# A change to a kernel

A Trainium2 kernel in Tile. Each change is traced through the code before it is run; then its result is given, and at the end why.

## The inputs

From the reference program:

~~~python
kernel_name = 'mk_sandwich_d1_jaxref_r4_8b3aa0'
~~~

The reference program's inputs, by name, type and shape:

~~~text
L0_attn_x: float32 [4, 1024, 256]
L0_attn_Wq: float32 [256, 256]
L0_attn_bq: float32 [256]
L0_attn_Wk: float32 [256, 256]
L0_attn_bk: float32 [256]
L0_attn_Wv: float32 [256, 256]
L0_attn_bv: float32 [256]
L0_attn_Wp: float32 [256, 256]
L0_attn_bp: float32 [256]
L0_ffn_w1_w: float32 [1024, 256]
L0_ffn_w1_s: float32 [1024]
L0_ffn_w2_w: float32 [1024, 256]
L0_ffn_w2_s: float32 [1024]
L0_ffn_h1_w: float32 [1024, 1024]
L0_ffn_h1_s: float32 [1024]
L0_ffn_h2_w: float32 [1024, 1024]
L0_ffn_h2_s: float32 [1024]
L0_ffn_w3_w: float32 [256, 1024]
L0_ffn_w3_s: float32 [256]
~~~

## The kernel

This version passes the check below. Parts that the changes do not touch are left out, as marked.

~~~python
from contextlib import ExitStack
import concourse.bass as bass
import concourse.tile as tile
from concourse import mybir
from concourse._compat import with_exitstack
from concourse.masks import make_identity
F32 = mybir.dt.float32
F32R = mybir.dt.float32r
I32 = mybir.dt.int32
AF = mybir.ActivationFunctionType
# ... lines 11 to 16 stand in the diff
@with_exitstack
def sandwich_kernel(
    ctx: ExitStack,
    tc: tile.TileContext,
    x: bass.AP,
    wqT: bass.AP,
    bq: bass.AP,
    wkT: bass.AP,
    bk: bass.AP,
    wvT: bass.AP,
    bv: bass.AP,
    wpT: bass.AP,
    bp: bass.AP,
    w1T: bass.AP,
    s1: bass.AP,
    w2T: bass.AP,
    s2: bass.AP,
    h1T: bass.AP,
    sh1: bass.AP,
    h2T: bass.AP,
    sh2: bass.AP,
    w3T: bass.AP,
    s3: bass.AP,
    out: bass.AP,
):
    nc = tc.nc
    B, T, C = x.shape
    F = w1T.shape[1]
    KC = C // P
    NF = F // P
    DH = C // HEADS
    NG = HEADS // 4
    NT = T // P
    NQ = T // 512
    SCALE = DH ** -0.5
    assert DH == 16 and T == 1024 and C == 256
    const = ctx.enter_context(tc.tile_pool(name="const", bufs=1))
    small = ctx.enter_context(tc.tile_pool(name="small", bufs=4))
    x_sb = const.tile([P, B, NT, C], F32, tag="x", name="x_sb")
    def load_x(b, sl):
        nc.sync.dma_start(x_sb[:, b, sl, :], x[b].rearrange("(n p) c -> p n c", p=P)[:, sl, :])
    for i in range(2):
        load_x(0, bass.ts(i, NT // 2))
    ident = const.tile([P, P], F32, tag="ident", name="ident")
    make_identity(nc, ident)
    s1_sb = const.tile([P, NF], F32, tag="s1", name="s1_sb")
    s2_sb = const.tile([P, NF], F32, tag="s2", name="s2_sb")
    sh1_sb = const.tile([P, NF], F32, tag="sh1", name="sh1_sb")
    sh2_sb = const.tile([P, NF], F32, tag="sh2", name="sh2_sb")
    s3_bc = const.tile([P, C], F32, tag="s3", name="s3_bc")
    w1_sb = const.tile([P, KC, F], F32R, tag="w1", name="w1_sb")
    w2_sb = const.tile([P, KC, F], F32R, tag="w2", name="w2_sb")
    h1a_sb = const.tile([P, NF // 2, F], F32R, tag="h1a", name="h1a_sb")
    fxnT_sb = [
        const.tile([P, KC, 512], F32R, tag=f"fxnT{i}", name=f"fxnT{i}_sb") for i in range(2)
    ]
    flag_sb = const.tile([1, 1], I32, tag="flag", name="flag_sb")
    wp_sb = const.tile([P, KC, C], F32, tag="wp", name="wp_sb")
    bz_bc = const.tile([P, C], F32, tag="bz", name="bz_bc")
    yT_last = const.tile([P, KC, 512], F32, tag="yTl", name="yT_last")
    row_ones_t = const.tile([1, P], F32, tag="row_ones_t", name="row_ones_t")
    nc.vector.memset(row_ones_t, 1.0)
    mhalf = const.tile([P, NT], F32, tag="mhalf", name="mhalf")
    nc.gpsimd.memset(mhalf, -0.5)
    def rstd(var, n, tag):
        ve = small.tile([P, n], F32, tag=f"ve{n}", name=f"ve_{tag}")
        nc.gpsimd.tensor_scalar(ve, var, EPS, None, ALU.add)
        rs = small.tile([P, n], F32, tag=f"rsp{n}", name=f"rsp_{tag}")
        nc.gpsimd.tensor_tensor(rs, ve, mhalf[:, :n], ALU.pow)
        return rs
    def stats(zs, tag):
        n = len(zs)
        mv = small.tile([P, n, 2], F32, tag=f"mvp{n}", name=f"mvp_{tag}")
        for i, z in enumerate(zs):
            st = small.tile([P, 6], F32, tag="bnst", name=f"bnstp_{tag}_{i}")
            nc.vector.bn_stats(st, z)
            nc.vector.bn_aggr(mv[:, i, :], st)
        return mv, rstd(mv[:, :, 1], n, tag)
# ... lines 95 to 103 stand in the diff
        bq_sb = ac.tile([P, KC], F32, tag="bq", name="bq_sb")
        bk_sb = ac.tile([P, KC], F32, tag="bk", name="bk_sb")
        avg = ac.tile([P, P], F32, tag="avg", name="avg")
        nc.vector.memset(avg, 1.0 / C)
        row_ones = ac.tile([P, 1], F32, tag="row_ones", name="row_ones")
        nc.vector.memset(row_ones, 1.0)
        ones_r = ac.tile([P, P], F32R, tag="ones_r", name="ones_r")
        nc.vector.tensor_scalar(ones_r, ident, 0.0, 1.0, ALU.mult, ALU.add)
        negmax = ac.tile([P, 4, 4, 32], F32, tag="negmax", name="negmax")
        nc.gpsimd.memset(negmax, 0.0)
        a2 = actx.enter_context(tc.tile_pool(name="a2", bufs=2))
        a3 = actx.enter_context(tc.tile_pool(name="a3", bufs=5))
        raw_w = {}
        for name, w in (("q", wqT), ("k", wkT), ("v", wvT), ("p", wpT)):
            raw_w[name] = a3.tile([P, 2, KC, C], F32, tag="e", name=f"raw_{name}")
            nc.scalar.dma_start(raw_w[name][:, 0], w.rearrange("(k p) o -> p k o", p=P))
        bv_cols = a3.tile([P, KC + 1, P], F32, tag="e", name="bv_cols", padded_shape=[P, 8, P])
        for dst, src in ((bq_sb, bq), (bk_sb, bk), (bv_cols[:, KC, 0:KC], bv)):
            nc.scalar.dma_start(dst, src)
        nc.scalar.dma_start(bz_bc, bp.partition_broadcast(P))
        warm = ac.tile([P, 1], F32, tag="warm", name="warm")
        nc.scalar.activation(warm, row_ones, AF.Exp)
        alpha_of = {}
# ... lines 127 to 141 stand in the diff
            nc.vector.tensor_add(sgn, w, sgn)
            for i in range(KC):
                nc.vector.tensor_mul(dst[:, i, :], sgn[:, i, :], alpha[:, :C])
        def projection_bias():
# ... lines 146 to 158 stand in the diff
            nc.sync.dma_start(s3_bc, s3.partition_broadcast(P))
        LEAD = 2
        STEPS = NT
        BLOCKS = B * NG * NQ
        total = BLOCKS * STEPS
# ... lines 164 to 173 stand in the diff
            def measure(half):
                tiles = range(half * NT // 2, (half + 1) * NT // 2)
                mv_of[half] = stats([x_sb[:, b, n, :] for n in tiles], f"x{b}_{half}")
            def norm(half, engine):
                mv, rs = mv_of.pop(half)
                xn = a2.tile([P, NT // 2, C], F32, tag="xn", name=f"xn_{b}_{half}")
                for i in range(NT // 2):
                    engine.tensor_scalar(
                        xn[:, i, :], x_sb[:, b, half * NT // 2 + i, :], mv[:, i, 0:1],
                        rs[:, i : i + 1], ALU.subtract, ALU.mult,
                    )
                xn_of[half] = xn
# ... lines 186 to 214 stand in the diff
                measure(h)
                norm(h, nc.gpsimd)
            return (
                [lambda h=h: ahead(h) for h in range(2)],
                [lambda h=h, k=k: turn(h, k) for h in range(2) for k in range(KC)],
                [lambda m=m: value(m) for m in range(NT // 2)],
            )
        def group_jobs(grp):
            b, c = divmod(grp, KC)
            def part(is_q, j, engine=nc.gpsimd):
                w, tag = (wq_sb, "q") if is_q else (wk_sb, "k")
                if j == 0:
                    pieces_of[grp, is_q] = [
# ... lines 228 to 244 stand in the diff
            if grp == 0:
                return part
            return [lambda i=i, j=j: part(i, j) for i in (True, False) for j in range(NQ)]
        def spread(u, queues=(nc.sync,)):
            grp, i = divmod(u, 2)
            q_of[u] = [
                a2.tile([P, T], F32R, tag=f"qs{n}", name=f"qs{n}_{u}") for n in range(2)
            ]
            k_of[u] = a2.tile([P, T], F32R, tag="ks", name=f"ks_{u}")
            for g in (2, 3, 0, 1):
                rows = slice(64 * i + 16 * g, 64 * i + 16 * g + 16)
                for half in range(2):
                    to = slice(32 * g + 16 * half, 32 * g + 16 * half + 16)
                    for dst, src in (
                        (q_of[u][0], pieces_of[grp, True][0]),
                        (q_of[u][1], pieces_of[grp, True][1]),
                        (k_of[u], pieces_of[grp, False][half]),
                    ):
                        queue = queues[half % len(queues)]
                        queue.dma_start(dst[to, :].bitcast(F32), src[rows, :].bitcast(F32))
# ... lines 265 to 282 stand in the diff
                z = z_of[b, half]
                mv, rs = stats([z[:, i, :] for i in range(NT // 2)], f"z{b}_{half}")
                for i in range(NT // 2):
                    n = half * NT // 2 + i
                    nc.gpsimd.tensor_scalar(
                        z[:, i, :], z[:, i, :], mv[:, i, 0:1], rs[:, i : i + 1],
                        ALU.subtract, ALU.mult,
                    )
                    nc.gpsimd.tensor_add(x_sb[:, b, n, :], x_sb[:, b, n, :], z[:, i, :])
            return [lambda m=m: project(m) for m in range(2)] + [finish]
        def middle_input():
            st = {}
            def norm():
                tiles = [x_sb[:, 0, i, :] for i in range(4)]
                mv, rs = stats(tiles, "m0")
                st["xn"] = a2.tile([P, NT // 2, C], F32, tag="xn", name="xn_m0")
                for i, t in enumerate(tiles):
                    nc.gpsimd.tensor_scalar(
                        st["xn"][:, i, :], t, mv[:, i, 0:1], rs[:, i : i + 1],
# ... lines 302 to 335 stand in the diff
            nc.vector.tensor_tensor(full, nm[:, :, 0, :], nm[:, :, 1, :], ALU.min)
            high = small.tile([P, 4, 4], F32R, tag="nmhigh", name=f"nmhigh_{blk}")
            nc.vector.tensor_copy(high, full)
# ... lines 339 to 353 stand in the diff
            rows = slice(32 * g, 32 * g + 32)
            if n < 2:
# ... lines 356 to 367 stand in the diff
                    y_of[blk][32 * g : 32 * g + 32, cols],
                    v_of[b][:, n, :, :].rearrange("p h d -> p (h d)")[
                        :, bass.ds((4 * g4 + g) * (DH + 1), 32)
                    ],
                    e_of[s][g // 2][:, g % 2, cols],
# ... lines 373 to 378 stand in the diff
            if g4 == 0:
                yT_of[b, qb] = (
# ... lines 381 to 388 stand in the diff
                yn[:, :, 0:DH], yt[:, :, 0:DH],
                r.unsqueeze(2).to_broadcast([P, 16, DH]), ALU.mult,
            )
            yq = yt.rearrange("p c f -> p (c f)")
            nc.vector.transpose(yq, yn.rearrange("p c f -> p (c f)"))
            for g in range(4):
# ... lines 395 to 402 stand in the diff
            at = b * NG * NQ * STEPS + first
# ... lines 404 to 423 stand in the diff
            place((total - 16 + k, 1), lambda k=k, turn=turn: turn(k))
        for b in range(1, B):
            place((40 * b - 39, 0), lambda b=b: load_x(b, slice(0, NT)))
        raw_of = {}
        bits = ac.tile([P, 512], I32, tag="bits", name="bits")
        nc.gpsimd.memset(bits, 0)
        def weight_jobs():
            loads, stay, pass_by = [], [], []
            for dst, src in ((w1_sb, w1T), (w2_sb, w2T), (h1a_sb, h1T[0 : F // 2, :])):
                sv = src.rearrange("(k p) o -> p k o", p=P)
                for k in range(0, sv.shape[1], 2):
                    loads.append(
                        lambda to=dst[:, k : k + 2, :], frm=sv[:, k : k + 2, :]:
                        nc.gpsimd.dma_start(to, frm)
                    )
                for k in range(sv.shape[1]):
                    stay += [dst[:, k, bass.ts(j, 512)] for j in range(F // 512)]
            for src in (h1T[F // 2 : F, :], h2T, w3T):
                sv = src.rearrange("(k p) o -> p k o", p=P)
                width = min(512, sv.shape[2])
                n = 512 // width
                for k in range(0, sv.shape[1], n):
                    pass_by += [
                        sv[:, k : k + n, bass.ts(j, width)] for j in range(sv.shape[2] // width)
                    ]
            def gather(w):
                nc.vector.tensor_tensor(bits, bits, w.bitcast(I32), ALU.bitwise_or)
            def load(i):
                if i < len(pass_by):
                    raw_of[i] = a2.tile([P, 512], F32, tag="wraw", name=f"wraw_{i}", bufs=1)
                    nc.sync.dma_start(
                        raw_of[i].rearrange("p (k o) -> p k o", o=pass_by[i].shape[2]), pass_by[i]
                    )
            def take(i):
                gather(raw_of.pop(i))
                load(i + 1)
            def decide():
                nc.vector.tensor_scalar(bits, bits, 0xFFF, None, ALU.bitwise_and)
# ... lines 462 to 470 stand in the diff
                + [lambda i=i: take(i) for i in range(len(pass_by))]
                + [decide]
            )
# ... lines 474 to 481 stand in the diff
        measure, norm, turn, value = batch_jobs(0)
        part = group_jobs(0)
        magnitudes("q")
        magnitudes("k")
        nc.vector.tensor_scalar(bq_sb, bq_sb, SCALE, None, ALU.mult)
        measure(0)
        measure(1)
        norm(0, nc.vector)
        binarize("q", wq_sb)
        for k in range(KC):
            turn(0, k)
        part(True, 0)
        norm(1, nc.vector)
        for k in range(KC):
            turn(1, k)
        binarize("k", wk_sb)
        part(True, 1, nc.vector)
        part(False, 0, nc.vector)
        part(False, 1, nc.vector)
        magnitudes("v")
        spread(0, (nc.sync, nc.scalar))
        binarize("v", wv_sb)
        place((first, 0), lambda: magnitudes("p"))
        place((first + 1, 0), lambda: binarize("p", wp_sb))
        place((first + 2, 0), projection_bias)
        for m in range(NT // 2):
            place((first + 3 + m, 0), lambda m=m: value(m))
        place((4, 0), load_scales)
        for s in range(first, total + 2):
            a = s - first
            second = 0 <= s < total
# ... lines 513 to 542 stand in the diff
        nc.scalar.activation(warm, row_ones, AF.Silu)
    def mlp(tag, low_too):
        with ExitStack() as fctx:
            def pool(name, bufs, **space):
                return fctx.enter_context(
                    tc.tile_pool(name=name + tag, bufs=bufs, reuse_waits="tile", **space)
                )
            fw = pool("fw", 1)
            f2 = pool("f2", 2)
            fctx.enter_context(tc.manual_schedule())
            ps_f = pool("ps_f", 5, space=PSUM)
            ps_o = pool("ps_o", 3, space=PSUM)
            blocks = B * T // 512
            per_batch = T // 512
            h1b_sb = fw.tile([P, NF // 2, F], F32R, tag="h1b", name="h1b_sb" + tag)
            h2_sb = fw.tile([P, NF, F], F32R, tag="h2", name="h2_sb" + tag)
            w3_sb = fw.tile([P, NF, C], F32R, tag="w3", name="w3_sb" + tag)
            w1_w, w2_w, h1_w, h2_w, w3_w = (
                (w1_sb,), (w2_sb,), (h1a_sb, h1b_sb), (h2_sb,), (w3_sb,)
            )
            def rows(w, k):
                n = w[0].shape[1]
                return w[k // n][:, k % n, :]
            def half_k(name, dtype=F32):
                return f2.tile([P, 512], dtype, tag="t", name=name, bufs=4)
            def pair_c(name):
                return f2.tile([P, 2, C], F32, tag="z", name=name)
            def fetch(raw, wT, ks, cols):
                raw = raw.rearrange("p (k o) -> p k o", o=cols.stop - cols.start)
                n = ks.stop - ks.start
                nc.sync.dma_start(
                    raw[:, :n, :], wT.rearrange("(k p) o -> p k o", p=P)[:, ks, cols]
                )
                return raw[:, :n, :]
            for dst, wT, parts in (
                (h1b_sb, h1T[F // 2 : F, :], 2), (h2_sb, h2T, 4), (w3_sb, w3T, 1)
            ):
                n = dst.shape[1] // parts
                for i in range(parts):
                    ks = bass.ts(i, n)
                    nc.gpsimd.dma_start(
                        dst[:, ks, :], wT.rearrange("(k p) o -> p k o", p=P)[:, ks, :]
                    )
            if low_too:
                for w in (w1_w, w2_w, h1_w, h2_w, w3_w):
                    for t in w:
                        for k in range(t.shape[1]):
                            nc.vector.tensor_copy(t[:, k, :], t[:, k, :].bitcast(F32))
            def low_piece(w, wT, ks, cols, name):
                raw = fetch(half_k("raw_" + name), wT, ks, cols)
                lo = half_k("low_" + name, F32R).rearrange(
                    "p (k o) -> p k o", o=cols.stop - cols.start
                )[:, : ks.stop - ks.start, :]
                for k in range(ks.start, ks.stop):
                    i = k - ks.start
                    nc.vector.tensor_sub(
                        lo[:, i, :], raw[:, i, :], rows(w, k)[:, cols].bitcast(F32)
                    )
                return lo
            def split(hi, lo, full):
                nc.vector.tensor_copy(hi, full)
                nc.vector.tensor_sub(lo, full, hi.bitcast(F32))
            def pieces(name):
                return [
                    f2.tile([P, NF, 512], F32R, tag=f"h{i}", name=f"{name}_{i}") for i in range(2)
                ]
            def tokens(blk, i):
                b, j = divmod(blk, per_batch)
                return x_sb[:, b, 4 * j + i, :]
            def products(w, wT, src, cs, name, done):
                n_k = len(w) * w[0].shape[1]
                out = {}
                def run(c, ks):
                    if c not in out:
                        out[c] = ps_f.tile([P, 512], F32, tag="f", name=f"{name}_{c}")
                    cols = slice(P * c, P * c + P)
                    lo = None
                    for k in ks:
                        if low_too and k % 4 == 0:
                            lo = low_piece(
                                w, wT, slice(k, min(k + 4, n_k)), cols, f"{name}_{c}_{k}"
                            )
                        ws = [rows(w, k)[:, cols]] + ([lo[:, k % 4, :]] if low_too else [])
                        for i, wk in enumerate(ws):
# ... lines 627 to 635 left out
                for c in cs:
                    run(c, range(n_k - 2, n_k) if c in head else range(n_k))
                    done(c, out.pop(c))
            xn_of, xnT_of_blk = {}, {}
            warm2 = f2.tile([P, 1], F32, tag="warm", name="warm" + tag, bufs=1)
            def norm(blk):
                mv, rs = stats([tokens(blk, i) for i in range(4)], f"f{tag}{blk}")
                xn_of[blk] = [pair_c(f"fxn{tag}_{blk}_{i}") for i in range(2)]
                for i in range(4):
                    nc.gpsimd.tensor_scalar(
                        xn_of[blk][i // 2][:, i % 2, :], tokens(blk, i), mv[:, i, 0:1],
                        rs[:, i : i + 1], ALU.subtract, ALU.mult,
                    )
            def turn(blk):
                xnT = fxnT_sb
                for k in range(KC):
                    tr = ps_o.tile([P, 512], F32, tag="o", name=f"ftr{tag}_{blk}_{k}")
                    for i in range(4):
                        nc.tensor.transpose(
                            tr[:, bass.ts(i, P)],
                            xn_of[blk][i // 2][:, i % 2, bass.ts(k, P)], ident,
                        )
                    split(xnT[0][:, k, :], xnT[1][:, k, :], tr)
                xnT_of_blk[blk] = xnT
            def hidden(blk, name, w, wT, scale, src, beside):
                dst = pieces(f"{name}{tag}_{blk}")
                def done(c, ps):
                    g = half_k(f"{name}f{tag}_{blk}_{c}")
                    nc.scalar.activation(g, ps, AF.Gelu, scale=scale[:, c : c + 1])
                    split(dst[0][:, c, :], dst[1][:, c, :], g)
                    for job in beside.get(c, ()):
                        job()
                products(w, wT, src, list(range(NF)), f"{name}{tag}_{blk}", done)
                return dst
            def gated(blk):
                xnT = xnT_of_blk.pop(blk)
                h = pieces(f"h{tag}_{blk}")
                gates = {}
                def gate(c, ps):
                    gates[c] = half_k(f"gate{tag}_{blk}_{c}")
                    nc.scalar.activation(gates[c], ps, AF.Silu, scale=s1_sb[:, c : c + 1])
                products_of = []
                def pieces_behind():
                    c, g = products_of.pop(0)
                    split_act(h[0][:, c, :], h[1][:, c, :], g)
                def split_act(hi, lo, full):
                    nc.scalar.copy(hi, full)
                    rests.append((hi, lo, full))
                rests = []
                def up(c, ps):
                    g = half_k(f"hf{tag}_{blk}_{c}")
                    nc.vector.scalar_tensor_tensor(
                        g, ps, s2_sb[:, c : c + 1], gates.pop(c), ALU.mult, ALU.mult
                    )
                    products_of.append((c, g))
                    rest()
                def rest():
                    for hi, lo, full in rests:
                        nc.vector.tensor_sub(lo, full, hi.bitcast(F32))
                    rests.clear()
                for c in range(NF):
                    products(w1_w, w1T, xnT, [c], f"p1{tag}_{blk}", gate)
                    if products_of:
                        pieces_behind()
                    products(w2_w, w2T, xnT, [c], f"p2{tag}_{blk}", up)
                pieces_behind()
                rest()
                nc.scalar.activation(warm2, s3_bc[:, 0:1], AF.Gelu)
                return h
            def down(blk, g2):
                zs = [pair_c(f"fz{tag}_{blk}_{i}") for i in range(2)]
                z = [zs[i // 2][:, i % 2, :] for i in range(4)]
                out_ps = {}
                def run(i, ks):
                    if i not in out_ps:
                        out_ps[i] = ps_o.tile([P, 512], F32, tag="o", name=f"fzp{tag}_{blk}_{i}")
                    lo = None
                    for k in ks:
                        if low_too and k % 2 == 0:
                            lo = low_piece(
                                w3_w, w3T, slice(k, k + 2), slice(0, C), f"w3{tag}_{blk}_{i}_{k}"
                            )
                        ws = [w3_sb[:, k, :]] + ([lo[:, k % 2, :]] if low_too else [])
                        for n, wk in enumerate(ws):
                            for j in range(2):
                                nc.tensor.matmul(
                                    out_ps[i][:, :C], g2[j][:, k, bass.ts(i, P)], wk,
# ... lines 723 to 730 left out
                for i in range(4):
                    run(i, range(NF - 2, NF) if i in head else range(NF))
                    nc.vector.tensor_mul(z[i], out_ps[i][:, :C], s3_bc)
                    if at_end and i == 2:
                        first = stats(z[:3], f"fz{tag}{blk}")
                def measure():
                    return stats(z, f"fz{tag}{blk}")
                def finish(mv, rs):
# ... lines 739 to 743 left out
                    nc.sync.dma_start(
                        out[b, bass.ts(j, 512), :].rearrange("(n p) c -> p n c", p=P),
                        x_sb[:, b, bass.ts(j, 4), :],
# ... lines 747 to 750 left out
                for i in range(4):
                    mv, rs = first if i < 3 else last
# ... lines 753 to 756 left out
                    engine = nc.gpsimd if i < 3 else nc.vector
                    engine.tensor_add(tokens(blk, i), tokens(blk, i), z[i])
# ... lines 759 to 762 left out
            def last_projection():
                zps = []
                for m in range(2):
                    zp = ps_o.tile([P, 512], F32, tag="o", name=f"zp{tag}_{m}")
                    for i in range(2):
                        to = zp[:, bass.ts(i, C)]
                        nc.tensor.matmul(to, row_ones_t, bz_bc[0:1, :], start=True, stop=False)
                        for k in range(KC):
                            nc.tensor.matmul(
                                to, yT_last[:, k, bass.ts(2 * m + i, P)], wp_sb[:, k, :],
                                start=False, stop=(k == KC - 1),
                            )
                        zps.append(to)
                mv, rs = stats(zps, f"z{tag}")
                zs = [pair_c(f"z{tag}_{i}") for i in range(2)]
                for i, zp in enumerate(zps):
                    z = zs[i // 2][:, i % 2, :]
                    nc.vector.tensor_scalar(
                        z, zp, mv[:, i, 0:1], rs[:, i : i + 1], ALU.subtract, ALU.mult
                    )
                    to = x_sb[:, B - 1, NT // 2 + i, :]
                    nc.gpsimd.tensor_add(to, to, z)
            xnT_of_blk[0] = fxnT_sb
# ... lines 786 to 801 left out
    few = nc.values_load(flag_sb)
# ... lines 803 to 806 left out
def kernel(**inputs):
# ... lines 808 to 816 left out
    ins = [
# ... lines 818 to 830 left out
    for i, v in enumerate(ins):
        name = f"in_{i}_dram"
        arrays[name] = np.ascontiguousarray(v)
        args.append(
            nc.dram_tensor(name, v.shape, mybir.dt.from_np(v.dtype), kind="ExternalInput").ap()
        )
    args.append(
# ... lines 838 to 843 left out
~~~

## The check

Each version is built for the chip and then run in the instruction-level simulator with its race detector on. The run must end, and the outputs must be finite and agree with the reference within bounds. A version can fail by a data race, a semaphore race, a deadlock, NaN or inf, wrong values, a read of memory that it has not written, or a refusal by the build. The simulator fills memory that was never written with NaN and refuses most reads of bytes that still belong to an earlier tile. Tile gives a tile its slot at its first write; tiles of one tag take their slots in the order in which the code first writes them, while other ready work may be reordered; a deadlock over slots is found when the kernel is built.

## Change 1, to the kernel above

~~~diff
--- before.py
+++ after.py
@@ -11,6 +11,7 @@
 ALU = mybir.AluOpType
 AX = mybir.AxisListType
 PSUM = bass.MemoryType.PSUM
+SYNC = mybir.DependencyInfo(mybir.DependencyClass.Sync, mybir.DependencyReason.DATA)
 P = 128
 HEADS = 16
 EPS = 1e-5
@@ -95,9 +96,61 @@
     with ExitStack() as actx:
         ac = actx.enter_context(tc.tile_pool(name="ac", bufs=1))
         actx.enter_context(tc.manual_schedule())
-        ps_a = actx.enter_context(tc.tile_pool(name="ps_a", bufs=2, space=PSUM))
-        ps_b = actx.enter_context(tc.tile_pool(name="ps_b", bufs=3, space=PSUM))
-        ps_y = actx.enter_context(tc.tile_pool(name="ps_y", bufs=1, space=PSUM))
+        ps = actx.enter_context(tc.tile_pool(name="ps", bufs=1, space=PSUM))
+        through = ps.tile([P, 7, 512], F32, tag="through", name="through")
+        banks = list(range(7))
+        written, read = ({i: [] for i in range(7)} for _ in range(2))
+        def halves(order, seconds, firsts, depth):
+            best = None
+            for k in range(seconds + firsts, 8):
+                some = order[:k]
+                for lo in [i for i in some if i + 1 in some] if firsts else [None]:
+                    pair = [lo, lo + 1] if firsts else []
+                    rest = [i for i in some if i not in pair][:seconds]
+                    for two in (rest, rest[::-1]):
+                        late = max((order.index(i) for i in pair), default=0)
+                        cost = 10 * (k - seconds - firsts) + (late < k - 1)
+                        new = [i for i in order if i not in two + pair]
+                        new += two[:1] + pair + two[1:]
+                        if depth and (best is None or cost < best[0]):
+                            cost += halves(new, seconds, firsts, depth - 1)[0]
+                        if best is None or cost < best[0]:
+                            best = cost, two, pair, new
+                if best:
+                    return best
+        def take(seconds, firsts):
+            _, two, pair, new = halves(banks, seconds, firsts, 3 if seconds and firsts else 0)
+            pair = sorted(pair, key=banks.index)
+            banks[:] = new
+            return two, pair
+        def bank():
+            def then(b):
+                rest = [i for i in banks if i != b]
+                return rest[:3] + [b] + rest[3:]
+            b = min(banks[:3], key=lambda b: halves(then(b), 2, 2, 2)[0])
+            banks[:] = then(b)
+            return b
+        def state(access, engine, after, others, operands=()):
+            for other in others:
+                tc.declare_no_dep(
+                    access.ins, group=other, keep=[*after, *operands], reason="another bank"
+                )
+            for earlier in after:
+                tc.add_manual_dep(access.ins, earlier.name, SYNC, reason="the same bank")
+            tc.add_to_no_dep_group(engine, access.ins)
+            return access.ins
+        def put(b, access, operands=()):
+            state(access, "PE", read[b], ("ACT", "DVE"), operands)
+            if read[b]:
+                written[b].clear()
+                read[b] = []
+            written[b].append(access.ins)
+        def got(banks, engine, access, for_pe=False):
+            others = [o for o in ("PE", "ACT", "DVE") if o != engine and not (for_pe and o == "PE")]
+            after = [i for b in banks for i in written[b]]
+            for b in banks:
+                read[b].append(access.ins)
+            return state(access, engine, after, others)
         wq_sb = ac.tile([P, KC, C], F32, tag="wq", name="wq_sb")
         wk_sb = ac.tile([P, KC, C], F32, tag="wk", name="wk_sb")
         wv_sb = ac.tile([P, KC, C], F32, tag="wv", name="wv_sb")
@@ -127,15 +180,16 @@
         def magnitudes(name):
             w, mag = raw_w[name][:, 0], raw_w[name][:, 1]
             nc.scalar.activation(mag, w, AF.Abs)
-            alpha_of[name] = ps_b.tile([P, 512], F32, tag="b", name=f"alpha_ps_{name}")
+            t = alpha_of[name] = bank()
             for i in range(KC):
-                nc.tensor.matmul(
-                    alpha_of[name][:, :C], avg, mag[:, i, :], start=(i == 0), stop=(i == KC - 1)
-                )
+                put(t, nc.tensor.matmul(
+                    through[:, t, :C], avg, mag[:, i, :], start=(i == 0), stop=(i == KC - 1)
+                ))
         def binarize(name, dst):
             w, sgn = raw_w[name][:, 0], raw_w[name][:, 1]
             alpha = a2.tile([P, 512], F32, tag="full", name=f"alpha_{name}")
-            nc.vector.tensor_copy(alpha[:, :C], alpha_of.pop(name)[:, :C])
+            t = alpha_of.pop(name)
+            got([t], "DVE", nc.vector.tensor_copy(alpha[:, :C], through[:, t, :C]))
             nc.vector.tensor_scalar(sgn, w, 0.0, None, ALU.is_lt)
             nc.vector.scalar_tensor_tensor(sgn, w, 0.0, sgn, ALU.is_gt, ALU.subtract)
             nc.vector.tensor_sub(sgn, sgn, w)
@@ -146,13 +200,13 @@
             nc.vector.tensor_copy(
                 bv_cols[:, 0:KC, :], bv_cols[:, KC, 0:KC].unsqueeze(2).to_broadcast([P, KC, P])
             )
-            bias_ps = ps_b.tile([P, 512], F32, tag="b", name="bias_ps")
+            t = bank()
             for i in range(KC):
-                nc.tensor.matmul(
-                    bias_ps[:, :C], bv_cols[:, i, :], wp_sb[:, i, :],
+                put(t, nc.tensor.matmul(
+                    through[:, t, :C], bv_cols[:, i, :], wp_sb[:, i, :],
                     start=(i == 0), stop=(i == KC - 1),
-                )
-            nc.vector.tensor_add(bz_bc, bz_bc, bias_ps[:, :C])
+                ))
+            got([t], "DVE", nc.vector.tensor_add(bz_bc, bz_bc, through[:, t, :C]))
         def load_scales():
             for dst, src in ((s1_sb, s1), (s2_sb, s2), (sh1_sb, sh1), (sh2_sb, sh2)):
                 nc.sync.dma_start(dst, src)
@@ -164,10 +218,9 @@
         pieces_of, q_of, k_of, nmT_of, v_of, xnT_of, yT_of, nm_of, e_of, y_of = (
             {} for _ in range(10)
         )
+        xnT_by, nmT_by = {b: [] for b in range(B)}, {}
         yn = ac.tile([P, 16, 32], F32, tag="yn", name="yn")
         nc.gpsimd.memset(yn, 1.0)
-        def b_tile(name):
-            return ps_b.tile([P, 512], F32, tag="b", name=name)
         def batch_jobs(b):
             xn_of = {}
             mv_of = {}
@@ -186,29 +239,31 @@
             def turn(half, k):
                 if (half, k) == (0, 0):
                     xnT_of[b] = ac.tile([P, KC, T], F32, tag="xnT", name=f"xnT_{b}")
-                tr = b_tile(f"xtr_{b}_{half}_{k}")
+                t = bank()
                 for i in range(NT // 2):
-                    nc.tensor.transpose(
-                        tr[:, bass.ts(i, P)], xn_of[half][:, i, bass.ts(k, P)], ident
-                    )
-                nc.scalar.copy(xnT_of[b][:, k, bass.ts(half, 512)], tr)
+                    put(t, nc.tensor.transpose(
+                        through[:, t, bass.ts(i, P)], xn_of[half][:, i, bass.ts(k, P)], ident
+                    ))
+                xnT_by[b].append(got([t], "ACT", nc.scalar.copy(
+                    xnT_of[b][:, k, bass.ts(half, 512)], through[:, t, :]
+                ), for_pe=True))
             def value(m):
                 if m == 0:
                     v_of[b] = a2.tile([P, NT, HEADS + 1, DH + 1], F32, tag="v", name=f"v_{b}")
                     nc.gpsimd.memset(v_of[b][:, :, :, DH], 1.0)
                     nc.gpsimd.memset(v_of[b][:, :, HEADS, 0:DH], 1.0)
-                vp = b_tile(f"vp_{b}_{m}")
+                t = bank()
                 for i in range(2):
                     for k in range(KC):
-                        nc.tensor.matmul(
-                            vp[:, bass.ts(i, C)],
+                        put(t, nc.tensor.matmul(
+                            through[:, t, bass.ts(i, C)],
                             xnT_of[b][:, k, bass.ts(2 * m + i, P)], wv_sb[:, k, :],
                             start=(k == 0), stop=(k == KC - 1),
-                        )
-                nc.scalar.copy(
+                        ), xnT_by[b])
+                got([t], "ACT", nc.scalar.copy(
                     v_of[b][:, 2 * m : 2 * m + 2, 0:HEADS, 0:DH],
-                    vp.rearrange("p (n h d) -> p n h d", n=2, d=DH),
-                )
+                    through[:, t, :].rearrange("p (n h d) -> p n h d", n=2, d=DH),
+                ))
             if b == 0:
                 return measure, norm, turn, value
             def ahead(h):
@@ -228,17 +283,18 @@
                         ac.tile([P, T], F32R, tag=f"{tag}{i}", name=f"{tag}{i}_{grp}")
                         for i in range(2)
                     ]
-                pp = b_tile(f"pp_{grp}_{is_q}_{j}")
+                t = bank()
                 for k in range(KC):
-                    nc.tensor.matmul(
-                        pp, w[:, k, bass.ts(c, P)], xnT_of[b][:, k, bass.ts(j, 512)],
+                    put(t, nc.tensor.matmul(
+                        through[:, t, :], w[:, k, bass.ts(c, P)],
+                        xnT_of[b][:, k, bass.ts(j, 512)],
                         start=(k == 0), stop=(k == KC - 1),
-                    )
+                    ), xnT_by[b])
                 full = a2.tile([P, 512], F32, tag="full", name=f"full_{grp}_{is_q}_{j}")
-                nc.scalar.activation(
-                    full, pp, AF.Identity, bias=(bq_sb if is_q else bk_sb)[:, c : c + 1],
-                    scale=SCALE if is_q else 1.0,
-                )
+                got([t], "ACT", nc.scalar.activation(
+                    full, through[:, t, :], AF.Identity,
+                    bias=(bq_sb if is_q else bk_sb)[:, c : c + 1], scale=SCALE if is_q else 1.0,
+                ))
                 hi, lo = (t[:, bass.ts(j, 512)] for t in pieces_of[grp, is_q])
                 engine.tensor_copy(hi, full)
                 engine.tensor_sub(lo, full, hi.bitcast(F32))
@@ -265,18 +321,20 @@
         z_of = {}
         def project_jobs(b, half):
             def project(m):
-                zp = b_tile(f"zp_{b}_{half}_{m}")
+                t = bank()
                 for i in range(2):
                     for k in range(KC):
-                        nc.tensor.matmul(
-                            zp[:, bass.ts(i, C)],
+                        put(t, nc.tensor.matmul(
+                            through[:, t, bass.ts(i, C)],
                             yT_of[b, half][:, k, bass.ts(2 * m + i, P)], wp_sb[:, k, :],
                             start=(k == 0), stop=(k == KC - 1),
-                        )
+                        ))
                 if m == 0:
                     z_of[b, half] = a2.tile([P, NT // 2, C], F32, tag="xn", name=f"z_{b}_{half}")
                 z = z_of[b, half][:, 2 * m : 2 * m + 2, :]
-                nc.scalar.copy(z, zp.rearrange("p (n c) -> p n c", n=2))
+                got([t], "ACT", nc.scalar.copy(
+                    z, through[:, t, :].rearrange("p (n c) -> p n c", n=2)
+                ))
                 for i in range(2):
                     nc.gpsimd.tensor_add(z[:, i, :], z[:, i, :], bz_bc)
             def finish():
@@ -302,34 +360,34 @@
                         ALU.subtract, ALU.mult,
                     )
             def turn(k):
-                tr = b_tile(f"mtr0_{k}")
+                t = bank()
                 for i in range(4):
-                    nc.tensor.transpose(
-                        tr[:, bass.ts(i, P)], st["xn"][:, i, bass.ts(k, P)], ident
-                    )
-                nc.scalar.copy(fxnT_sb[0][:, k, :], tr)
-                nc.vector.tensor_sub(fxnT_sb[1][:, k, :], tr, fxnT_sb[0][:, k, :].bitcast(F32))
+                    put(t, nc.tensor.transpose(
+                        through[:, t, bass.ts(i, P)], st["xn"][:, i, bass.ts(k, P)], ident
+                    ))
+                hi, lo = (f[:, k, :] for f in fxnT_sb)
+                got([t], "ACT", nc.scalar.copy(hi, through[:, t, :]))
+                got([t], "DVE", nc.vector.tensor_sub(lo, through[:, t, :], hi.bitcast(F32)))
             return norm, turn
         def first_tile(a):
             blk, i = divmod(a, STEPS)
             return blk // NQ, blk, i // 2, i % 2
-        def first_pass(a, s, pair, n):
+        def first_pass(a, g, t, n):
             u, blk, n4, j = first_tile(a)
-            q = q_of[u][n]
             qt = (blk % NQ) * 4 + n4
-            for h in range(2):
-                rows = slice(32 * (2 * pair + h), 32 * (2 * pair + h) + 32)
-                nc.tensor.matmul(
-                    s[:, h, :], q[rows, bass.ts(qt, P)], k_of[u][rows, bass.ts(j, 512)],
-                    start=(n == 0), stop=(n == 1),
-                )
-        def first_max(a, s, pair):
+            rows = slice(32 * g, 32 * g + 32)
+            put(t, nc.tensor.matmul(
+                through[:, t, :], q_of[u][n][rows, bass.ts(qt, P)],
+                k_of[u][rows, bass.ts(j, 512)], start=(n == 0), stop=(n == 1),
+            ))
+        def first_max(a, banks, pair):
             u, blk, n4, j = first_tile(a)
             if blk not in nm_of:
                 nm_of[blk] = a2.tile([P, 4, 2, 4], F32, tag="nm", name=f"nm_{blk}")
-            nc.vector.tensor_reduce(
-                nm_of[blk][:, n4, j, 2 * pair : 2 * pair + 2], s, AX.X, ALU.max, negate=True
-            )
+            got(banks, "DVE", nc.vector.tensor_reduce(
+                nm_of[blk][:, n4, j, 2 * pair : 2 * pair + 2],
+                through[:, min(banks) : max(banks) + 1, :], AX.X, ALU.max, negate=True,
+            ))
         def combine(blk):
             nm = nm_of.pop(blk)
             full = small.tile([P, 4, 4], F32, tag="nmfull", name=f"nmfull_{blk}")
@@ -339,15 +397,17 @@
             nc.vector.tensor_copy(negmax[:, :, :, 0], high.bitcast(F32))
             nc.vector.tensor_sub(negmax[:, :, :, 1], full, high.bitcast(F32))
         def shift(blk):
-            tr = ps_a.tile([P, 2, 512], F32, tag="a", name=f"mtr_{blk}")
+            t = bank()
             for i in range(4):
-                nc.tensor.transpose(
-                    tr[:, 0, bass.ts(i, P)],
+                put(t, nc.tensor.transpose(
+                    through[:, t, bass.ts(i, P)],
                     negmax[:, i, :, :].rearrange("p g j -> p (g j)"),
                     ident,
-                )
+                ))
             nmT_of[blk] = a2.tile([P, 512], F32R, tag="nmT", name=f"nmT_{blk}")
-            nc.scalar.copy(nmT_of[blk], tr[:, 0, :])
+            nmT_by[blk] = got(
+                [t], "ACT", nc.scalar.copy(nmT_of[blk], through[:, t, :]), for_pe=True
+            )
         def second_pass(s, g, t, n):
             blk, kt = divmod(s, STEPS)
             u, qb = divmod(blk, NQ)
@@ -356,12 +416,15 @@
                 lhs, rhs = k_of[u][rows, bass.ts(kt, P)], q_of[u][n][rows, bass.ts(qb, 512)]
             else:
                 lhs, rhs = ones_r[rows, :], nmT_of[blk][rows, :]
-            nc.tensor.matmul(t, lhs, rhs, start=(n == 0), stop=(n == 2))
+            put(
+                t, nc.tensor.matmul(through[:, t, :], lhs, rhs, start=(n == 0), stop=(n == 2)),
+                [nmT_by[blk]] if n == 2 else [],
+            )
         def attend(s, part):
             blk, n = divmod(s, STEPS)
             b, g4 = divmod(blk // NQ, NG)
             if n == 0 and part == 0:
-                y_of[blk] = ps_y.tile([P, 512], F32, tag="y", name=f"y_{blk}")
+                y_of[blk] = ps.tile([P, 512], F32, tag="y", name=f"y_{blk}")
             cols = bass.ts(part, 256)
             for g in range(4):
                 nc.tensor.matmul(
@@ -373,6 +436,10 @@
                     start=(n == 0 and part == 0), stop=(n == STEPS - 1),
                     skip_group_check=True,
                 )
+        yt_of = {}
+        def turn_y(blk):
+            yt_of[blk] = a2.tile([P, 16, 32], F32, tag="yt", name=f"yt_{blk}")
+            nc.vector.transpose(yt_of[blk].rearrange("p c f -> p (c f)"), y_of.pop(blk))
         def divide(blk):
             u, qb = divmod(blk, NQ)
             b, g4 = divmod(u, NG)
@@ -381,8 +448,7 @@
                     ac.tile([P, KC, 512], F32, tag=f"yT{qb}", name=f"yT{qb}_{b}")
                     if (b, qb) != (B - 1, NQ - 1) else yT_last
                 )
-            yt = a2.tile([P, 16, 32], F32, tag="yt", name=f"yt_{blk}")
-            nc.vector.transpose(yt.rearrange("p c f -> p (c f)"), y_of.pop(blk))
+            yt = yt_of.pop(blk)
             r = a2.tile([P, 16], F32, tag="r", name=f"r_{blk}")
             nc.vector.reciprocal(r, yt[:, :, DH])
             nc.vector.tensor_tensor(
@@ -395,8 +461,11 @@
                 to = slice(64 * (g4 % 2) + DH * g, 64 * (g4 % 2) + DH * g + DH)
                 nc.sync.dma_start(yT_of[b, qb][to, g4 // 2, :], yq[32 * g : 32 * g + DH, :])
         jobs = {}
-        def place(at, job):
+        beside_pe = []
+        def place(at, job, on_pe=False):
             jobs.setdefault(at, []).append(job)
+            if on_pe:
+                beside_pe.append(at)
         first = -STEPS - LEAD
         for b in range(1, B):
             norms, turns, values = batch_jobs(b)
@@ -404,20 +473,20 @@
             for i, job in enumerate(norms):
                 place((at - 26 + 2 * i, 0), job)
             for i, job in enumerate(turns):
-                place((at - 18 + i // 2, i % 2), job)
+                place((at - 18 + i // 2, i % 2), job, True)
             for i, job in enumerate(values):
-                place((at + 4 + i // 2, i % 2), job)
+                place((at + 4 + i // 2, i % 2), job, True)
         for u in range(1, B * NG):
             at = u * NQ * STEPS + first
             if u % 2 == 0:
                 for job, when in zip(group_jobs(u // 2), (-14, -12, -10, -8)):
-                    place((at + when, 1), job)
+                    place((at + when, 1), job, True)
             place((at - 6, 0), lambda u=u: spread(u))
         for b in range(B):
             for half in range(2 if b < B - 1 else 1):
                 at = (((b + 1) * NG - 1) * NQ + half + 1) * STEPS + (4, 8)[half]
                 for i, job in enumerate(project_jobs(b, half)):
-                    place((at + i, 1), job)
+                    place((at + i, 1), job, i < 2)
         norm, turn = middle_input()
         place((total - 20, 0), norm)
         for k in range(KC):
@@ -462,9 +531,10 @@
                 some = ac.tile([P, 1], F32, tag="some", name="some")
                 nc.vector.tensor_reduce(some, bits, AX.X, ALU.max)
                 nc.vector.tensor_scalar(some, some, 0.0, None, ALU.is_gt)
-                fl = b_tile("flag_ps")
-                nc.tensor.matmul(fl[0:1, 0:1], some, row_ones, start=True, stop=True)
-                nc.vector.tensor_copy(flag_sb, fl[0:1, 0:1])
+                t = bank()
+                fl = through[0:1, t, 0:1]
+                put(t, nc.tensor.matmul(fl, some, row_ones, start=True, stop=True))
+                got([t], "DVE", nc.vector.tensor_copy(flag_sb, fl))
             return loads, (
                 [lambda w=w: gather(w) for w in stay[:-1]]
                 + [lambda: (gather(stay[-1]), load(0))]
@@ -474,8 +544,10 @@
         loads, gathers = weight_jobs()
         for i, job in enumerate(loads):
             place((34 + 2 * i, 0), job)
-        for i, job in enumerate(gathers):
-            place((50 + 4 * i, 1), job)
+        at = 44
+        for job in gathers:
+            at, slot = min((k for k in beside_pe if at + 3 <= k[0] <= at + 5), default=(at + 4, 1))
+            place((at, slot), job)
         def run_jobs(s, slot):
             for job in jobs.pop((s, slot), ()):
                 job()
@@ -513,30 +585,41 @@
             if second:
                 e_of[s] = []
             for half in range(2):
-                bt = []
+                second_of, first_of = [], []
                 if second:
                     e_of[s].append(a3.tile([P, 2, 512], F32, tag="e", name=f"e_{s}_{half}"))
-                    bt = [(g, b_tile(f"sb_{s}_{g}")) for g in (2 * half, 2 * half + 1)]
+                two, pair = take(2 * second, 2 * (a < total))
+                if second:
+                    second_of = list(zip((2 * half, 2 * half + 1), two))
                 if a < total:
-                    at_ = ps_a.tile([P, 2, 512], F32, tag="a", name=f"sa_{a}_{half}")
+                    first_of = [
+                        (2 * (1 - half) + t - min(pair), t, begin) for begin, t in enumerate(pair)
+                    ]
                 for n in range(3):
-                    for g, t in bt:
+                    for g, t in second_of[:1]:
                         second_pass(s, g, t, n)
-                    if a < total and n < 2:
-                        first_pass(a, at_, 1 - half, n)
-                for g, t in bt:
-                    nc.scalar.activation(e_of[s][half][:, g % 2, :], t, AF.Exp)
+                    for g, t, begin in first_of:
+                        if 0 <= n - begin < 2:
+                            first_pass(a, g, t, n - begin)
+                    for g, t in second_of[1:]:
+                        second_pass(s, g, t, n)
+                for g, t in second_of:
+                    got([t], "ACT", nc.scalar.activation(
+                        e_of[s][half][:, g % 2, :], through[:, t, :], AF.Exp
+                    ))
                 if a < total:
-                    first_max(a, at_, 1 - half)
+                    first_max(a, pair, 1 - half)
                 if 0 <= s - 1 < total:
                     attend(s - 1, half)
+                if half == 0 and s > STEPS and s % STEPS == 1:
+                    divide(s // STEPS - 1)
                 run_jobs(s, half)
             if a < total and a % STEPS == STEPS - 1:
                 combine(a // STEPS)
             if a >= STEPS and a % STEPS == 0 and a // STEPS - 1 < BLOCKS:
                 shift(a // STEPS - 1)
             if s >= STEPS and s % STEPS == 0:
-                divide(s // STEPS - 1)
+                turn_y(s // STEPS - 1)
         for at in sorted(jobs):
             for job in jobs[at]:
                 job()
~~~

### Trace

1. Hunks in order.
 - Header: adds `SYNC`, a Sync/DATA dependency.
 - Pools: `ps_a`, `ps_b`, `ps_y` become one pool `ps` (bufs=1) with `through` [P, 7, 512]. New helpers are `halves`, `take`, `bank`, `state`, `put` and `got`.
 - `magnitudes`, `binarize`, bias, batch `turn`, `value`, `part`, `project`: each takes a bank index, with `put` around PE writes and `got` around reads.
 - New lists `xnT_by` and `nmT_by` hold ACT copies that feed PE.
 - Middle `turn`: an ACT copy and a DVE subtract both read one bank.
 - `first_pass`, `first_max`, `shift`, `second_pass`: index banks of `through`.
 - `attend`, `turn_y`, `divide`: `y` moves to `ps`, and the division is split over two steps.
 - `place`, `gathers`: new placement times.
 - Main loop: `take` picks banks, and the first pass staggers its two banks by `begin`.

2. PSUM space. `through` is 7 × 512 × 4 = 14336 bytes per partition, seven banks. Tag `y` is 2048 bytes, one bank. The sum is 16384, all 8 banks. `ps_f` and `ps_o` are opened in `mlp`, after `actx` has closed. The space fits exactly.

3. Bank choice. `halves(order, 2, 2, depth)` starts at k=4 and stops at the first k that yields an adjacent `lo, lo+1` plus two others. At k=7 every bank is in `some`, so a result always exists. For `take(0, 0)` at the tail, k=0 gives `rest=[]`, `pair=[]`, which is valid. For `take(0, 2)` in the lead, two adjacent banks come back. `first_max` slices `min(banks) : max(banks) + 1`, always two banks, and fills two columns of `nm`. The group index `2*(1-half) + t - min(pair)` matches that slice whichever order the pair is sorted into.

4. First-pass stagger. With `begin` 0 the bank runs at n=0,1; with `begin` 1, at n=1,2. Each receives `n - begin` = 0 with start and 1 with stop. Two second-pass banks get n=0,1,2 with start at 0 and stop at 2. Each group has its own bank, so no `first_mm` clears another group's bits.

5. Bank reuse. In `put`, the first write after a read takes `after = read[b]` and adds manual SYNC edges, then empties `read[b]`. Later writes of the same group sit behind the first on PE; the Trainium skill (PSUM page) states that MATMULs start and complete in program order. `got` takes all of `written[b]` for every bank it reads. Write-after-read and read-after-write on banks therefore hold explicitly.

6. What else does `state` remove? It calls `tc.declare_no_dep(access.ins, group=other, keep=[*after, *operands])`. The object is the whole instruction, not the PSUM operand. Any edge to a member of that group vanishes unless listed in `keep`. The code relies on this reading: the matmuls of `value` and `part` pass `xnT_by[b]`, and `second_pass` passes `nmT_by[blk]` at n=2. Both are SBUF inputs written by grouped ACT copies. So each grouped access needs a check: is any non-PSUM operand produced by a grouped instruction on another engine?

7. PE accesses under that check. `mag` comes from an ungrouped ACT activation. `xn` comes from gpsimd or ungrouped DVE. `negmax` comes from ungrouped DVE work in `combine`. `wp_sb`, `wq_sb` and `wk_sb` end in ungrouped DVE work; `yT_of` comes by DMA. `some` is an ungrouped reduction. `xnT_of` and `nmT_of` are kept. `attend` is not wrapped, so its edges to the exponentials in `e_of` and to `v_of` stay. These close.

8. ACT accesses. Overwriting `xnT` or `nmT` while PE still reads it is covered by `for_pe=True`, which leaves the PE group undeclared. For `e_of` the earlier readers are ungrouped `attend` matmuls. The z copy can take an `xn` slot whose readers were grouped transposes; those transposes were already waited for by earlier ACT copies out of their banks, and ACT is strict FIFO. This closes without the dropped edge.

9. DVE accesses. `binarize`, the bias add, `first_max` and the flag copy read PSUM plus data from ungrouped instructions or from DVE itself. The remaining case is the middle `turn`:
 `got([t], "ACT", nc.scalar.copy(hi, through[:, t, :]))`
 `got([t], "DVE", nc.vector.tensor_sub(lo, through[:, t, :], hi.bitcast(F32)))`
 The first call ends with `tc.add_to_no_dep_group("ACT", copy)`. The second has `others = ["PE", "ACT"]`, since `for_pe` is False and only DVE is excluded. Its `after` is `written[t]`, the four transposes, and `got` passes no `operands`. So `keep` has four PE instructions and not the copy.

10. Does the DVE subtract need the copy? `hi` is `fxnT_sb[0][:, k, :]`, written by the copy and read by the subtract: a true read-after-write in SBUF from ACT to DVE. The declaration on group "ACT" removes that edge, and no `add_manual_dep` restores it. Could another order stand in? The subtract waits for the transposes on PE, but those precede the copy and say nothing about its end. An earlier DVE wait can only concern earlier ACT work. `manual_schedule` fixes issue order per engine, not order between engines. Nothing closes this.

11. The same pair also shares bank t. ACT reads `through[:, t, :]` while DVE reads the same columns, both released by the same last transpose. The Trainium skill's PSUM page says two engines on one bank and quadrant collide, ScalarE-read against VectorE-read included. The edge that would have serialized them went with the same declaration.

12. Is it reached? `place((total - 16 + k, 1), ...turn(k))` puts it in the main loop for each k of KC = 2. Both visits build the pair; `hi` for k=0 and k=1 are distinct halves, each first written by its own copy. Bytes read early would be unwritten.

13. Remaining places. `turn_y(0)` runs at the end of s=8 after `attend(7)`; `attend(8, 0)` at s=9 takes `y` after it. `divide(0)` runs at s=9, since 9 > 8 and 9 % 8 == 1. The last `turn_y` is at s=total and the last `divide` at s=total+1, inside `range(first, total + 2)`. A missing last block is ruled out. The new gather times keep list order, so each `load` precedes its `take`.

14. Weighing. The bank bookkeeping, space and accumulation groups hold. The fault is the SBUF operand `hi`, whose producer is in the excluded ACT group and missing from `keep`, together with an unordered ACT/DVE read pair of one PSUM bank. It rests on reading `declare_no_dep` as dropping every unkept edge, which the `operands` lists imply. The forecast is a data race in the middle `turn`.

Verdict before the run: it fails with a data race (chance of passing: 23 in 100).

### Result

The version failed with a data race.

~~~text
PsumBankConflict: PSUM bank conflict (core 0): Activation READ(through_95) and the earlier DVE READ(through_95) both use PSUM bank 1, partitions 0-31, and nothing orders them: the earlier instruction is DVE instruction #37 and engine Activation is only synchronized with DVE instructions through #36.
Prior Instruction I-223 : DVE TensorCopy wait:S[PE_49]>=18 out=[dt.float32@alpha_k_222_set:[[512, 128], [1, 256]]] in=[dt.float32@through_95_set+512:[[3584, 128], [1, 256]]]  update:S[DVE_49]++1
Current Instruction I-216 : ACT TensorCopy wait:S[PE_49]>=18 out=[dt.float32@xnT_0_188_set+512:[[2048, 128], [1, 512]]] in=[dt.float32@through_95_set+512:[[3584, 128], [1, 512]]]  update:S[Activation_49]++1
~~~

## Trying a fix

The ACT copy I-216 is that of `turn(1, 0)`, into `xnT_0` at +512; DVE copy I-223 is `binarize("k")` filling `alpha_k`. Both read bank 1. `bank()` puts its choice at index 3, so one later call makes it eligible again, read or not. `turn(1, 0)` thus takes the bank that `magnitudes("k")` filled before anything reads it. `read[1]` is empty, so `put` neither waits nor clears `written[1]`: both copies wait for PE 18, which is 2 + 2 + 4 + 4 + 2 + 4, and the means are overwritten. A repair must read a bank before another is chosen. Copying inside `magnitudes` does so, also for "p", whose `binarize` follows several `take` calls. Separately, steps 9 to 11 show the middle `turn` lacking its ACT-to-DVE edge; `got` gains operands for it.

~~~diff
--- before.py
+++ after.py
@@ -146,7 +146,7 @@
                 read[b] = []
             written[b].append(access.ins)
-        def got(banks, engine, access, for_pe=False):
+        def got(banks, engine, access, for_pe=False, operands=()):
             others = [o for o in ("PE", "ACT", "DVE") if o != engine and not (for_pe and o == "PE")]
-            after = [i for b in banks for i in written[b]]
+            after = [i for b in banks for i in written[b]] + [*operands]
             for b in banks:
                 read[b].append(access.ins)
@@ -181,14 +181,14 @@
             w, mag = raw_w[name][:, 0], raw_w[name][:, 1]
             nc.scalar.activation(mag, w, AF.Abs)
-            t = alpha_of[name] = bank()
+            t = bank()
             for i in range(KC):
                 put(t, nc.tensor.matmul(
                     through[:, t, :C], avg, mag[:, i, :], start=(i == 0), stop=(i == KC - 1)
                 ))
+            alpha = alpha_of[name] = a2.tile([P, 512], F32, tag="full", name=f"alpha_{name}")
+            got([t], "DVE", nc.vector.tensor_copy(alpha[:, :C], through[:, t, :C]))
         def binarize(name, dst):
             w, sgn = raw_w[name][:, 0], raw_w[name][:, 1]
-            alpha = a2.tile([P, 512], F32, tag="full", name=f"alpha_{name}")
-            t = alpha_of.pop(name)
-            got([t], "DVE", nc.vector.tensor_copy(alpha[:, :C], through[:, t, :C]))
+            alpha = alpha_of.pop(name)
             nc.vector.tensor_scalar(sgn, w, 0.0, None, ALU.is_lt)
             nc.vector.scalar_tensor_tensor(sgn, w, 0.0, sgn, ALU.is_gt, ALU.subtract)
@@ -367,6 +367,8 @@
                     ))
                 hi, lo = (f[:, k, :] for f in fxnT_sb)
-                got([t], "ACT", nc.scalar.copy(hi, through[:, t, :]))
-                got([t], "DVE", nc.vector.tensor_sub(lo, through[:, t, :], hi.bitcast(F32)))
+                copied = got([t], "ACT", nc.scalar.copy(hi, through[:, t, :]))
+                got([t], "DVE", nc.vector.tensor_sub(
+                    lo, through[:, t, :], hi.bitcast(F32)
+                ), operands=[copied])
             return norm, turn
         def first_tile(a):
~~~

Every bank's content now has its readers stated before the bank can be chosen again, and the middle subtraction waits for its copy. `alpha_q` and `alpha_k` fill both `full` slots, but `binarize("q")` frees one before `part(True, 0)`, and `binarize("k")` comes before `part(True, 1)`; no space is added. The DVE waits earlier for PE, which needs no later DVE work. What weighs against passing is another dropped edge later in the run. Chance of passing: 77 in 100.

The patched version passed the check.

The run confirms that the patched lines pass, not that each was needed: no run tested `operands=[copied]` or the change for "p" alone, and nothing ran on a chip. "must read a bank before another is chosen" is too strong: before the same bank is chosen again suffices. For "p" the "several `take` calls" are two: the second half of step `first` and the first half of step `first + 1`. The patch cures the fault and gives up delaying the q and k alpha copies past `measure`. `bank()` itself is unchanged and could still hand out the unread bank of a caller that defers its read.

## Why change 1 failed

The rule is that a bank may be chosen again only after its last reader is stated; `put` sees only readers already listed. The kernel's own bookkeeping needs this. Before the change, `alpha_of` held tiles of `ps_b`, and Tile kept a slot until its last use.

A chip would be harmed: the Trainium skill's PSUM page reports a collision for ScalarE-read against VectorE-read, and alpha is wrong anyway.

The trace in hindsight. The forecast of a data race was right, but its place was not: steps 9 to 12 found that `got` leaves an ACT and a DVE reader of one bank unordered, and placed it in the middle `turn`; the run stopped in setup.

Step 5, "hold explicitly", is false: with `read[b]` empty, `put` adds no edge and overwrites an unread bank.

Step 8, "For `e_of` the earlier readers are ungrouped", is false for the first five `e` tiles: they take the slots of `raw_w` and `bv_cols`, which grouped matmuls read. No fault follows, because each exponential waits for matmuls that come later on PE.

Step 9, "The remaining case is the middle `turn`", holds only for the non-PSUM operands that step 6 asks about: `binarize("k", wk_sb)` shares a bank with the copy of `turn(1, 0)`.

Step 14, "The bank bookkeeping", does not hold. Step 3 tested `halves` and `take`, not the rotation in `bank()`.

Steps 6 and 10 rest on a reading of `declare_no_dep`; the message supports it for reads of one bank. Whether the `hi` race exists was not shown: the first run stopped before it, and the patched version adds the edge together with the other cure.

To carry over. When PSUM tiles become hand-rotated banks with hand-declared dependencies, list the bank calls between each write and its last read, check the rotation cannot return that bank sooner, and check that readers of one bank on different engines are ordered with each other.
